# A change to a kernel

A Trainium2 kernel in raw Bass. Each change is traced through the code before it is run; then its result is given, and at the end why.

## The inputs

From the reference program:

~~~python
kernel_name = 'mk_recurrent_d1_jaxref_r4_6bab86'
~~~

The reference program's inputs, by name, type and shape:

~~~text
L0_attn_x: float32 [2, 2048, 256]
L0_attn_in_proj_w: float32 [1024, 256]
L0_attn_conv_w: float32 [512, 4]
L0_attn_conv_b: float32 [512]
L0_attn_x_proj_w: float32 [48, 512]
L0_attn_dt_proj_w: float32 [512, 16]
L0_attn_dt_proj_b: float32 [512]
L0_attn_A_log: float32 [512, 16]
L0_attn_D: float32 [512]
L0_attn_out_proj_w: float32 [256, 512]
L0_attn_mlp_w1: float32 [1024, 256]
L0_attn_mlp_w2: float32 [256, 1024]
L0_ffn_gate_w: float32 [256, 8]
L0_ffn_gate_b: float32 [8]
L0_ffn_w1: float32 [8, 256, 1024]
L0_ffn_b1: float32 [8, 1024]
L0_ffn_w2: float32 [8, 1024, 256]
L0_ffn_b2: float32 [8, 256]
~~~

## The kernel

This version passes the check below. Parts that the changes do not touch are left out, as marked.

~~~python
from contextlib import ExitStack
import concourse.bass as bass
from concourse import mybir
F32 = mybir.dt.float32
I32 = mybir.dt.int32
ALU = mybir.AluOpType
ACT = mybir.ActivationFunctionType
AX_X = mybir.AxisListType.X
P = 128
BATCH, SEQ, DM = 2, 2048, 256
DI = 2 * DM
NS = 16
RK = 16
XD = RK + 2 * NS
TAPS = 4
NE, HID = 8, 1024
BT = 512
NB = BATCH * SEQ // BT
NT = BT // P
AT = NB * NT
KC = DM // P
DC = DI // P
HC = HID // P
SLOTS = 256
UNITS = 2 * BATCH * SEQ // P + NE - 1
PAIRS = (UNITS - NE) // 2
TILES = UNITS - PAIRS
Z_ROWS = (UNITS + 3) // 4 * 4 * P
LN_EPS = 1e-5
RMS_EPS = 1.1920929e-07
P_CONVW = 0
P_CONVB = P_CONVW + DC * TAPS
P_DTB = P_CONVB + DC
P_D = P_DTB + DC
P_ALOG = P_D + DC
P_GATE = P_ALOG + NS * DC
P_XPROJ = P_GATE + KC * NE
P_END = P_XPROJ + DC * XD
W1_COLS = KC * HID + HC
NK = NB * NS * DC
NV = NK // 2
BASE_STEP = NS * DC
GROUPS = [((1,) * NS,) * 2] + [((4,) * 4,) * 2] * (NB - 2) + [((4,) * 3 + (1,) * 4, (2,) * 2 + (1,) * 12)]
HX = 5
STEPS_A = {"LOADX": 0, "XR": 7, "TR0": 11, "TR1": 13, "XD": 40, "BOUT": 42, "DT0": 44, "DT1": 46, "DT2": 48, "DT3": 50,
           "SPE": 51, "SPL": 52, "DTA0": 53, "DTU0": 55, "DTA1": 64, "DTU1": 68}
for c in range(DC):
    STEPS_A.update({"IN%d" % c: 15 + 6 * c, "CV%da" % c: 17 + 6 * c, "CV%db" % c: 18 + 6 * c, "CV%dc" % c: 19 + 6 * c,
                    "TH%d" % c: 19 + 6 * c, "SL%d" % c: 21 + 6 * c})
STEPS_C = {"YE0": 38, "YE1": 38, "LOADN": 67, "Z0": 41, "Z1": 45,
           "YE2": 70, "YE3": 70, "Z2": 71, "Z3": 73, "OUT0": 77, "OUT1": 79, "RMS": 81, "RCP": 82, "NORM": 82,
           "T10": 84, "T11": 86, "M100": 92, "M101": 95, "M102": 97, "M103": 99, "M200": 102, "M201": 104,
           "M110": 107, "M111": 109, "M112": 111, "M113": 114, "M210": 117, "M211": 119, "STORE": 121}
FIRST = """A.LOADX A.XR A.TR0 A.TR1 R.TX00 R.TX01 L.L1 L.L2 A.IN0 A.IN1 A.CV0a A.CV0b A.CV0c A.TH0 L.L3 A.IN2
 A.CV1a A.CV1b A.CV1c A.TH1 A.SL0 A.IN3 R.LG0 L.L4 A.CV2a A.CV2b A.CV2c A.TH2 A.SL1 L.L5 A.CV3a A.CV3b A.CV3c A.TH3 A.SL2 A.SL3
 L.L6 L.L7 L.ROOT L.XN A.XD A.BOUT A.DT0 A.DT1 A.DT2 A.DT3 R.TX10 R.TX11 R.LG1 A.SPE A.SPL R.TX20 R.TX21 R.LG2
 R.TX30 R.TX31 R.LG3 A.DTA0 A.DTU0 A.DTA1 A.DTU1"""
R_AT = 13
R_FIRST = 4
M_ORDER = sorted(range(TILES), key=lambda i: (i + 0.5) / PAIRS if i < PAIRS else (i - PAIRS + 0.5) / (TILES - PAIRS))
def size(i):
    return 2 if M_ORDER[i] < PAIRS else 1
def m_work(i):
    return ["UP%d" % u for u in range(2 * size(i))] + ["MT"] + ["DN%d" % r for r in range(size(i))] + ["NEXT"]
M_FROM, M_TO = 66, NK - 38
D_VECTOR = 5
D_STEPS = [{"GA": M_TO + 1 + 7 * g, "MX": M_TO + 11 + 7 * g} for g in range(5)] + [
    {"GA": NK + 2, "MX": NK + 16}, {"GA": NK + 10, "MX": NK + 36}, {"GA": NK + 16, "MX": NK + 54, "FI": NK + 59}]
COST = {"UP": 4, "MT": 1, "DN": 9, "TR": 1, "IN": 4, "XD": 8, "DT": 2, "Z": 4, "OU": 8, "T1": 1,
        "M1": 4, "M2": 8}
VECTOR_WORK = ("RO", "CV", "SL", "YE", "Z0", "Z1", "Z2", "Z3", "OU", "RC", "M1", "AD", "FI")
BETWEEN = ("CV", "YE", "OU", "M2")
LATER = {"act": {"R": 1, "M": 1, "C": 1, "A": 1}, "dve": {"M": 1, "C": 1, "A": 0}, "pool": {"Y": 1, "A": 1},
         "pe": {"Y": 4}, "sp": {"M": 2}}
def y_units():
    units, q = [], 0
    for n in range(NB):
        for sizes in GROUPS[n]:
            for size in sizes:
                units += [(q, j, size) for j in range(size)]
                q += 1
    return units
Y_UNIT = y_units()
Y_GROUPS = Y_UNIT[-1][0] + 1
LAST_UNIT = {q: v for v, (q, j, size) in enumerate(Y_UNIT)}
FIRST_UNIT = {q: v for v, (q, j, size) in enumerate(Y_UNIT) if j == 0}
def adds_before(v):
    return sum(1 for u in range(v) if Y_UNIT[u][1])
def y_buffers():
    free, table, back = [(-1, i, None) for i in range(HX)], [], []
    for v, (q, j, size) in enumerate(Y_UNIT):
        free += [e for e in back if e[0] <= 2 * v + 99]
        back = []
        free.sort(key=lambda e: e[0])
        at, buf, what = free.pop(0)
        table.append((buf, what))
        if j:
            back.append((2 * v + 4, buf, ("summed", adds_before(v) + 1)))
        if j == size - 1:
            back.append((2 * v + 6, table[FIRST_UNIT[q]][0], ("y_acc", q + 1)))
    return table
HX_OF = y_buffers()
def cost(kind, name):
    if kind == "Y":
        return 4 if name == "ACC" else 0
    if kind not in "MAC" or name[:3] in ("DTA", "DTU"):
        return 0
    return COST.get(name[:2], COST.get(name[:1], 0))
def events():
    out = [[] for _ in range(NK + 2 * BASE_STEP + 200)]
    for k in range(NK):
        out[k].append(("S", "STEP", k))
    for i in range(8):
        out[R_AT + i + (i > 3)].append(("R", "RO%d" % i, None))
    for g in range(R_FIRST, NB):
        at = R_AT - 3 * (NB - g)
        out[at] += [("R", "TX%d0" % g, None), ("R", "TX%d1" % g, None)]
        out[at + 2].append(("R", "LG%d" % g, None))
    out[R_AT + 4].append(("R", "BL", None))
    for z in range(Z_ROWS // (NT * P)):
        out[1 + z].append(("R", "ZERO", z))
    for t in range(AT):
        out[R_AT + 9 + t * 5 // 4].append(("R", "SC%d" % t, None))
    for v in range(NV):
        if Y_UNIT[v][1]:
            out[2 * v + 1].append(("Y", "ADD", v))
        if Y_UNIT[v][1] == Y_UNIT[v][2] - 1:
            out[2 * v + 1].append(("Y", "ACC", Y_UNIT[v][0]))
    for n in range(NB):
        for name, at in STEPS_C.items():
            if n == 0 and name in ("YE0", "YE1"):
                at = NS * 2 + 3
            out[n * BASE_STEP + at].append(("C", name, n))
        for name, at in STEPS_A.items():
            if n + 1 < NB:
                out[n * BASE_STEP + at].append(("A", name, n + 1))
    for g in range(NB):
        at = D_STEPS[g]
        out[at["GA"]].append(("D", "GA", g))
        for i in range(2 * NT):
            out[at["GA"] + (i * 7 // 8 if g < 5 else 0)].append(("D", "G%d" % i, g))
        out[max(at["GA"], D_STEPS[g - 2]["MX"] + 3) if g >= 2 else at["GA"]].append(("D", "LD", g))
        out[at["MX"] - 4].append(("D", "GT", g))
        out[at["MX"]] += [("D", "MX0", g), ("D", "MX1", g)]
        if g >= D_VECTOR:
            out[at["MX"]] += [("D", "AD0", g), ("D", "AD1", g)]
        fi = at.get("FI", at["MX"] + 1)
        out[fi] += [("D", "FI0", g), ("D", "FI1", g)]
        out[fi + 1].append(("D", "ST", g))
    work = [(w, t) for t in range(TILES) for w in m_work(t)]
    other = [sum(cost(kind, name) for kind, name, i in slot) for slot in out]
    total = sum(cost("M", w) for w, t in work) + sum(other[M_FROM:M_TO])
    out[M_FROM - 3].append(("R", "FETCH", None))
    out[M_FROM].append(("M", "START", None))
    spent = 0
    for k in range(M_FROM, M_TO):
        spent += other[k]
        while work and (k == M_TO - 1 or spent + cost("M", work[0][0]) / 2 < total * (k + 1 - M_FROM) / (M_TO - M_FROM)):
            spent += cost("M", work[0][0])
            out[k].append(("M", *work.pop(0)))
    rank = {kind: i for i, kind in enumerate("SRYMCAD")}
    return [(k, *e) for k, slot in enumerate(out) for e in sorted(slot, key=lambda e: rank[e[0]])]
EVENTS = events()
def steps(engine):
    later = LATER.get(engine, {})
    return [(k, e) for k, q, e in sorted((k + later.get(name[:2], later.get(kind, 0)), q, (kind, name, i))
                                         for q, (k, kind, name, i) in enumerate(EVENTS))]
def program(engine):
    return [e for k, e in steps(engine)]
PROLOGUE = [(kind, name, 0 if kind == "A" else None) for kind, name in (e.split(".") for e in FIRST.split())]
# ... lines 171 to 186 left out
def bank_uses():
    at = {engine: {event: (k, place) for place, (k, event) in enumerate(steps(engine))} for engine in ("act", "dve")}
    count, table, until = [0] * 4, {}, [(-99, b) for b in range(4)]
    def take(key):
        engine, event = reader(*key)
        read = at[engine][event][0] if event in at[engine] else PROLOGUE.index(event) - len(PROLOGUE)
        until.sort()
        bank = until.pop(0)[1]
        until.append((read, bank))
        table[key] = (bank, count[bank])
        count[bank] += 1
    for kind, name, i in PROLOGUE + program("pe"):
# ... lines 199 to 214 left out
        elif kind == "D" and name in ("GT", "MX0", "MX1"):
            take(key)
    return table
def tanh_order():
    return [e for e in program("act") if e[0] == "C" and (e[1][0] == "Z" or e[1][:2] == "M1")]
USES = bank_uses()
TANHS = tanh_order()
TANH_AT = {key: q for q, key in enumerate(TANHS)}
def mamba_moe(nc, x, params, weights, w_dt, moe1, moe2, moe_b2, gate_b, mlp, out, bc_rows, xn_rows, s_rows,
              slot_x, slot_y):
    with ExitStack() as ctx:
        def sb(name, shape, dtype=F32):
            return ctx.enter_context(nc.sbuf_tensor(name, shape, dtype))
        def sem(name):
            return ctx.enter_context(nc.semaphore(name))
# ... lines 230 to 263 left out
        dbu = sb("dbu", [P, 3, 2, BT])
        hxc = sb("hxc", [P, HX, 2, BT])
        st = sb("st", [P, AT, 6])
        mv = sb("mv", [P, AT, 2])
# ... lines 268 to 279 left out
        AE = AT * NE
# ... lines 281 to 284 left out
        GATEB, RED, STEPS, TI, EF, EO, ECMP, PLACE, SMALL = 64, 72, 104, 136, 176, 216, 256, 576, 832
# ... lines 286 to 296 left out
        zeros = xc[:, 1, 0:2, :].rearrange("p c t -> p (c t)")
        ZROWS = NT * P
        gy = [w.rearrange("p (k t d) -> p k t d", k=2, t=NT) for w in
              (w1[:, 0:KC * HID], late[:, 2 * HC * SLOTS + W1_COLS:])]
        sx = [w.rearrange("p (k t d) -> p k t d", k=2, t=NT) for w in
              (late[:, 0:HC * SLOTS], dtu[:, 0, :, :].rearrange("p c t -> p (c t)"))]
        diag = [w.rearrange("p (k t m) -> p k t m", k=2, t=NT) for w in (xs_flat, ys_flat)]
        gate_t = xdT[0:NE, :]
        b2 = xsT[0:NE, 0, :]
        state = ctx.enter_context(nc.psum_tensor("state", [P, 2, BT], F32))
        ysum = ctx.enter_context(nc.psum_tensor("ysum", [P, 2, BT], F32))
        prod = ctx.enter_context(nc.psum_tensor("prod", [P, 4, BT], F32))
        params_in = sem("params_in")
        wm_in = sem("wm_in")
        consts = sem("consts")
        full_ = [sem("full%d" % i) for i in range(4)]
        free_ = [sem("free%d" % i) for i in range(4)]
        x_in = [sem("x_in%d" % g) for g in range(NB)]
        neg_a_ready = sem("neg_a_ready")
        halved = sem("halved")
        stats = sem("stats")
        ln_root = sem("ln_root")
        xn_ready = sem("xn_ready")
        xn_out = sem("xn_out")
        zero_out = sem("zero_out")
        router = sem("router")
        router_exp = sem("router_exp")
        routed = sem("routed")
        scattered = sem("scattered")
        xa_in = sem("xa_in")
        xr_ready = sem("xr_ready")
        tap0 = sem("tap0")
        conv = sem("conv")
        tanh_c = sem("tanh_c")
        halo_kept = sem("halo_kept")
        b_out = sem("b_out")
        softplus = sem("softplus")
        ln_done = sem("ln_done")
        dt_ready = sem("dt_ready")
        dtu_ready = sem("dtu_ready")
        bb_in = [sem("bb_in%d" % i) for i in range(4)]
        cb_in = [sem("cb_in%d" % i) for i in range(4)]
        decay_ready = sem("decay_ready")
        dbu_ready = sem("dbu_ready")
        scanned = sem("scanned")
        hc_ready = sem("hc_ready")
        carried = sem("carried")
        summed = sem("summed")
        y_acc = sem("y_acc")
        y_free = sem("y_free")
        x1_in = sem("x1_in")
        z_tanh = sem("z_tanh")
        z_silu = sem("z_silu")
        squares = sem("squares")
        c_root = sem("c_root")
        c_inv = sem("c_inv")
        x1r_ready = sem("x1r_ready")
        m_tanh = sem("m_tanh")
        s_out = sem("s_out")
        w1_in = sem("w1_in")
        w2_in = sem("w2_in")
        xs_in = [sem("xs_in0"), sem("xs_in1")]
        ys_out = [sem("ys_out0"), sem("ys_out1")]
        gathered = [sem("gathered0"), sem("gathered1")]
        sx_in = [sem("sx_in0"), sem("sx_in1")]
        b2_in = sem("b2_in")
        d_diag = sem("d_diag")
        d_add = sem("d_add")
        d_gate = sem("d_gate")
        d_prod = sem("d_prod")
        stored = [sem("stored0"), sem("stored1")]
        x_t = x.rearrange("(b h t p) d -> h b p t d", b=BATCH, t=NT, p=P)
        out_t = out.rearrange("(b h t p) d -> h b p t d", b=BATCH, t=NT, p=P)
        xn_t = xn_rows.rearrange("(m p t) d -> m p (t d)", p=P, t=NT)
        s_t = s_rows.rearrange("(m p t) d -> m p (t d)", p=P, t=NT)
        def tile_rows(slots_, i):
            at = M_ORDER[i] * 2 * P if size(i) == 2 else (PAIRS + M_ORDER[i]) * P
            return slots_[at:at + size(i) * P, :].rearrange("(p r) d -> p (r d)", p=P)
        def flat3(ap):
            return ap.rearrange("p t d -> p (t d)")
        def bank(key):
            return prod[:, USES[key][0], :]
        def full(eng, key):
            b, u = USES[key]
            eng.wait_ge(full_[b], u + 1)
        def free(eng, key):
            b, u = USES[key]
            if u:
                eng.wait_ge(free_[b], u)
        def read_out(eng, key):
            b, u = USES[key]
            eng.wait_ge(free_[b], u + 1)
        def tanh_buffer(key):
            return th[:, TANH_AT[key] % 2, :]
        def tanh_free(eng, key):
            if TANH_AT[key] >= 2:
                read_out(eng, TANHS[TANH_AT[key] - 2])
        def normed(eng, g):
            eng.wait_ge(xn_ready, (g + 1) * NT)
        def is_full(key):
            return full_[USES[key][0]], 1
        def is_free(key):
            return free_[USES[key][0]], 1
        CONSTS = 15
        NORM_STEPS = 7
        neg_a = par[:, P_ALOG:P_ALOG + NS * DC]
        def x_dst(g):
            return xn_all[:, g * NT:(g + 1) * NT, :]
        def unit(v):
            return v // (2 * NS), v // NS % 2, v % NS
        def col(k):
            n, h, s = unit(k // 2)
            return s * DC + 2 * h + k % 2
        def walk(engine, do):
            for kind, name, i in PROLOGUE:
                do(kind, name, i)
            do("S", "FIRST", None)
            for kind, name, i in program(engine):
                do(kind, name, i)
        block = ctx.enter_context(nc.Block())
        @block.sync
        def _(sp):
            sp.dma_start(x_dst(0), x_t[0, 0]).then_inc(x_in[0], 16)
            sp.dma_start(par[:, :], params).then_inc(params_in, 16)
            sp.dma_start(wts[:, :], weights).then_inc(params_in, 16)
            sp.dma_start(wdt[:, :], w_dt).then_inc(params_in, 16)
            sp.dma_start(gateb, gate_b.partition_broadcast(P)).then_inc(params_in, 16)
            for g in range(1, NB):
                sp.dma_start(x_dst(g), x_t[g // 2, g % 2]).then_inc(x_in[g], 16)
            def load_first(i):
                e = sp.value_load(eid[0:1, M_ORDER[i]:M_ORDER[i] + 1], min_val=0, max_val=NE - 1)
                sp.dma_start(w1[:, :], moe1[bass.ds(e, 1)].rearrange("a p n -> p (a n)")).then_inc(w1_in, 16)
            def load_second(i):
                e = sp.value_load(eid[0:1, M_ORDER[i]:M_ORDER[i] + 1], min_val=0, max_val=NE - 1)
                sp.dma_start(w2[:, :, :].rearrange("p k n -> p (k n)"),
                             moe2[bass.ds(e, 1)].rearrange("a p n -> p (a n)")).then_inc(w2_in, 16)
            def load_rows(i):
                sp.dma_start(xs[:, i % 2, 0:size(i), :].rearrange("p r d -> p (r d)"), tile_rows(slot_x, i)).then_inc(xs_in[i % 2], 16)
            def load_b(v):
                n, h, s = unit(v)
                if h == 0 and s == 0:
                    sp.wait_ge(b_out, n * 16 + 16)
                if v >= 4:
                    sp.wait_ge(dbu_ready, v - 3)
                sp.dma_start(bb[:, v % 4, :], bc_rows[n * 2 * NS + s, :].partition_broadcast(P)).then_inc(bb_in[v % 4], 16)
            def load_c(v):
                n, h, s = unit(v)
                if h == 0 and s == 0:
                    sp.wait_ge(b_out, n * 16 + 16)
                if v >= 4:
                    sp.wait_ge(hc_ready, 2 * (v - 3))
                sp.dma_start(cb[:, v % 4, :], bc_rows[n * 2 * NS + NS + s, :].partition_broadcast(P)).then_inc(cb_in[v % 4], 16)
            def do(kind, name, i):
# ... lines 450 to 460 left out
                elif kind == "L" and name == "XN":
                    for g in range(NB):
                        normed(sp, g)
                        sp.dma_start(xn_t[g], flat3(xn_all[:, g * NT:(g + 1) * NT, :])).then_inc(xn_out, 16)
                elif kind == "R" and name == "FETCH":
                    sp.wait_ge(scattered, 16 * 2 * AT)
# ... lines 467 to 477 left out
                elif kind == "A" and name == "LOADX" and i >= 1:
# ... lines 479 to 481 left out
                    if i >= 3:
                        full(sp, ("C", "T11", i - 3))
                    sp.dma_start(flat3(xb[:, :, :]), xn_t[i]).then_inc(xa_in, 16)
                elif kind == "C" and name == "LOADN":
                    if i == 0:
                        sp.wait_ge(routed, 2)
                    else:
                        sp.wait_ge(s_out, i * 16)
                    sp.dma_start(flat3(x1[:, :, :]), xn_t[i]).then_inc(x1_in, 16)
                elif kind == "C" and name == "STORE" and i < NB - 1:
                    read_out(sp, ("C", "M200", i))
                    read_out(sp, ("C", "M210", i))
                    sp.dma_start(s_t[i], flat3(x1[:, :, :])).then_inc(s_out, 16)
                elif kind == "D" and name == "LD":
                    if i == 0:
# ... lines 497 to 504 left out
                    if i < NB - 1:
                        sp.wait_ge(s_out, 16 * (i + 1))
                        sp.dma_start(flat3(sx[i % 2][:, 0]), s_t[i]).then_inc(sx_in[i % 2], 16)
                elif kind == "D" and name == "ST":
                    read_out(sp, (kind, "MX0", i))
# ... lines 510 to 521 left out
            for b in range(2):
                sp.wait_ge(stored[b], 16 * NB // 2)
                sp.wait_ge(ys_out[b], 16 * ((TILES + 1 - b) // 2))
        @block.gpsimd
        def _(pool):
            def iota(dst, pattern, cm=0, base=0):
                nc.gpsimd.iota(dst, pattern, base=base, channel_multiplier=cm,
                               allow_small_or_imprecise_dtypes=True).then_inc(consts, 1)
            nc.gpsimd.memset(ident[:, :], 0.0).then_inc(consts, 1)
            nc.gpsimd.memset(below[:, :], 0.0).then_inc(consts, 1)
            nc.gpsimd.memset(seg, 1.0).then_inc(consts, 1)
            pool.wait_ge(consts, 3)
            nc.gpsimd.affine_select(out=ident[:, :], in_=ident[:, :], compare_op=ALU.not_equal, fill=1.0,
                                    base=0, pattern=[[-1, P]], channel_multiplier=1).then_inc(consts, 1)
            nc.gpsimd.affine_select(out=below[:, :], in_=below[:, :], compare_op=ALU.is_ge, fill=1.0,
                                    base=0, pattern=[[-1, P]], channel_multiplier=1).then_inc(consts, 1)
            nc.gpsimd.memset(seg.rearrange("p (e t) -> p e t", e=NE)[:, :, 0:1], 0.0).then_inc(consts, 1)
            nc.gpsimd.memset(ones[:, :], 1.0).then_inc(consts, 1)
            nc.gpsimd.memset(zeros, 0.0).then_inc(consts, 1)
            iota(steps, [[P, AT]])
            iota(ti[:, 0:PAIRS], [[2, PAIRS]])
            iota(ti[:, PAIRS:TILES], [[1, TILES - PAIRS]], base=2 * PAIRS)
            iota(place, [[0, AT], [-1, NE]], base=NE)
            nc.gpsimd.memset(halo[:, :, :, :], 0.0).then_inc(consts, 1)
            nc.gpsimd.memset(carry[:, :, :], 0.0).then_inc(consts, 1)
            nc.gpsimd.memset(eps[:, :], RMS_EPS).then_inc(consts, 1)
            pool.wait_ge(consts, CONSTS)
            def scatter(j):
                for k in range(2):
                    pool.indirect_dma_start(
                        out=slot_x, out_offset=bass.IndirectOffsetOnAxis(ap=slots[:, k, j:j + 1], axis=0),
                        in_=xn_all[:, j, :], in_offset=None).then_inc(scattered, 16)
            def form(v):
                n, h, s = unit(v)
                if s == 0:
                    pool.wait_ge(dtu_ready, 2 * n + h + 1)
                pool.wait_ge(bb_in[v % 4], 16 * (v // 4) + 16)
                if v >= 3:
                    pool.wait_ge(scanned, 2 * (v - 3) + 2)
                b = bb[:, v % 4, :].rearrange("p (a t) -> p a t", a=1).broadcast_to([P, 2, BT])
                nc.gpsimd.tensor_tensor(dbu[:, v % 3, :, :], dtu[:, n % 2, 2 * h:2 * h + 2, :], b,
                                        ALU.mult).then_inc(dbu_ready, 1)
            def do(kind, name, i):
                if kind == "S" and name == "STEP" and i % 2 == 0 and i // 2 + 2 < NV:
                    form(i // 2 + 2)
                elif kind == "Y" and name == "ADD":
                    to, piece = HX_OF[FIRST_UNIT[Y_UNIT[i][0]]][0], HX_OF[i][0]
                    pool.wait_ge(hc_ready, 2 * i + 2)
                    if Y_UNIT[i][1] > 1:
                        pool.wait_ge(summed, adds_before(i))
                    nc.gpsimd.tensor_tensor(hxc[:, to, :, :], hxc[:, to, :, :], hxc[:, piece, :, :],
                                            ALU.add).then_inc(summed, 1)
                elif kind == "A" and name[:3] == "DTA":
                    p, q = i % 2, int(name[3])
                    pool.wait_ge(ln_done, 2 * i + q + 1)
                    half = dt[:, (2 * i + q) % 3, :, :]
                    nc.gpsimd.tensor_tensor(half, half,
                                            dtu[:, p, 2 * q:2 * q + 2, :], ALU.add).then_inc(dt_ready, 1)
                elif kind == "A" and name[:3] == "DTU":
                    p, q = i % 2, int(name[3])
                    pool.wait_ge(dt_ready, 2 * i + q + 1)
                    read_out(pool, (kind, "IN2", i))
                    read_out(pool, (kind, "IN3", i))
                    nc.gpsimd.tensor_tensor(dtu[:, p, 2 * q:2 * q + 2, :], dt[:, (2 * i + q) % 3, :, :],
                                            xc[:, p, 2 * q:2 * q + 2, :], ALU.mult).then_inc(dtu_ready, 1)
                    if i == 0 and q == 0:
                        form(0)
                        form(1)
                elif kind == "R" and name[:2] == "SC":
                    if name == "SC0":
                        pool.wait_ge(routed, 2)
                        pool.wait_ge(zero_out, 16 * (Z_ROWS // ZROWS))
                    scatter(int(name[2:]))
                elif kind == "D" and name[0] == "G" and name[1:].isdigit():
                    g, t, k = i, int(name[1:]) // 2, int(name[1:]) % 2
                    if g == 0 and t == 0 and k == 0:
                        for b in range(2):
                            pool.wait_ge(ys_out[b], 16 * ((TILES + 1 - b) // 2))
                    if g >= 2 and t == 0 and k == 0:
                        full(pool, (kind, "MX1", g - 2))
                        if g - 2 >= D_VECTOR:
                            pool.wait_ge(d_add, 8 * (g - 2 - D_VECTOR) + 8)
                    pool.indirect_dma_start(
                        out=gy[g % 2][:, k, t, :], out_offset=None, in_=slot_y,
                        in_offset=bass.IndirectOffsetOnAxis(ap=slots[:, k, g * NT + t:g * NT + t + 1], axis=0)
                    ).then_inc(gathered[g % 2], 16)
            walk("pool", do)
        @block.scalar
        def _(act):
            act.wait_ge(stats, NORM_STEPS)
            nc.scalar.activation(roots[:, :, 0:NT], roots[:, :, 0:NT], ACT.Sqrt).then_inc(ln_root, 1)
            act.wait_ge(params_in, 64)
            nc.scalar.activation(neg_a, neg_a, ACT.Exp).then_inc(neg_a_ready, 1)
            act.wait_ge(neg_a_ready, 1)
            nc.scalar.mul(neg_a, neg_a, -1.0).then_inc(neg_a_ready, 1)
            def decay(k):
                n, h, s = unit(k // 2)
                if k % 64 == 0:
                    act.wait_ge(neg_a_ready, 2)
# ... lines 621 to 811 left out
        def _(pe):
            pe.wait_ge(params_in, 64)
            pe.wait_ge(consts, CONSTS)
            def products(dst, lhs, rhs, n):
                for k in range(n):
                    last = pe.matmul(dst, lhs(k), rhs(k), start=(k == 0), stop=(k == n - 1))
                return last
            def transposes(dst, pieces):
                for j, src in enumerate(pieces):
                    last = pe.transpose(dst[:, j * P:j * P + P], src, ident[:, :])
                return last
            def do(kind, name, i):
                key = (kind, name, i)
                if kind == "A" and key in USES:
                    p = i % 2
                    dst = bank(key)
                    if name[:2] == "TR":
                        k = int(name[2])
                        if k == 0:
                            pe.wait_ge(xr_ready, i + 1)
                        free(pe, key)
                        last = transposes(dst, [xb[:, j, k * P:k * P + P] for j in range(NT)])
                    elif name[:2] == "IN":
                        c = int(name[2])
                        if c == 0:
                            read_out(pe, (kind, "TR0", i))
                            read_out(pe, (kind, "TR1", i))
                        free(pe, key)
                        last = products(dst, lambda k: w_in[:, k, c * P:c * P + P], lambda k: xrT[:, p, k, :], KC)
                    elif name[:2] == "XD":
                        read_out(pe, (kind, "IN2", i))
                        read_out(pe, (kind, "IN3", i))
                        free(pe, key)
                        last = products(dst[0:XD, :], lambda c: par[:, P_XPROJ + c * XD:P_XPROJ + c * XD + XD],
                                        lambda c: xc[:, p, c, :], DC)
                    else:
                        c = int(name[2])
                        if c == 0:
                            read_out(pe, (kind, "XD", i))
                        free(pe, key)
                        last = pe.matmul(dst, wdt[:, c * P:c * P + P], xdT[0:RK, :], start=True, stop=True)
                    last.then_inc(*is_full(key))
                elif kind == "Y" and name == "ACC":
                    v = LAST_UNIT[i]
                    first = FIRST_UNIT[i] % NS == 0
                    if first and v >= NS:
                        pe.wait_ge(y_free, 2 * (v // NS))
                    if Y_UNIT[v][1]:
                        pe.wait_ge(summed, adds_before(v) + 1)
                    else:
                        pe.wait_ge(hc_ready, 2 * v + 2)
                    for c in range(2):
                        last = pe.matmul(ysum[:, c, :], ident[:, :], hxc[:, HX_OF[FIRST_UNIT[i]][0], c, :], start=first,
                                         stop=v % NS == NS - 1)
                    last.then_inc(y_acc, 1)
                elif kind == "R" and name[:2] == "TX":
                    g, k = int(name[2]), int(name[3])
                    normed(pe, g)
                    free(pe, key)
                    transposes(bank(key), [xn_all[:, g * NT + j, k * P:k * P + P] for j in range(NT)]).then_inc(*is_full(key))
                elif kind == "R" and name[:2] == "LG":
                    g = int(name[2])
                    for k in range(KC):
                        read_out(pe, ("R", "TX%d%d" % (g, k), None))
                    key = ("R", "LG", None)
                    if g == 0:
                        free(pe, key)
                    for t in range(g * NT, g * NT + NT):
                        j = t - g * NT
                        last = products(bank(key)[:, t * NE:t * NE + NE], lambda k: xnT[g % 2][:, k, j * P:j * P + P],
                                        lambda k: par[:, P_GATE + k * NE:P_GATE + k * NE + NE], KC)
                    if g == NB - 1:
                        last.then_inc(*is_full(key))
                elif kind == "R" and name == "BL":
                    pe.wait_ge(router, 18)
                    free(pe, key)
                    pe.matmul(bank(key)[:, 0:AE], below[:, :], sel, start=True, stop=True)
                    pe.matmul(bank(key)[:, AE:2 * AE], ones[:, :], sel, start=True, stop=True).then_inc(*is_full(key))
                elif kind == "C" and name[:2] == "M2":
                    q, r = int(name[2]), int(name[3])
                    key = (kind, "M2%d0" % q, i)
                    if r == 0:
                        read_out(pe, (kind, "M1%d2" % q, i))
                        read_out(pe, (kind, "M1%d3" % q, i))
                        free(pe, key)
                    last = products(bank(key)[:, r * DM:r * DM + DM], lambda k: hid[:, 1, k, r * P:r * P + P],
                                    lambda k: wm2[:, k, :], HC)
                    if r == 1:
                        last.then_inc(*is_full(key))
                elif kind == "C" and key in USES:
                    p = i % 2
                    dst = bank(key)
                    if name[0] == "Z":
                        c = int(name[1]) + DC
                        free(pe, key)
                        last = products(dst, lambda k: w_in[:, k, c * P:c * P + P], lambda k: xrT[:, p, k, :], KC)
# ... lines 908 to 1003 left out
        def _(dve):
            count = [0]
            def norm_step(ins):
                count[0] += 1
                ins.then_inc(stats, 1)
                dve.wait_ge(stats, count[0])
            def token_stats(g):
                dve.wait_ge(x_in[g], 16)
                for t in range(NT):
                    last = nc.vector.bn_stats(st[:, g * NT + t, :], xn_all[:, g * NT + t, :])
                norm_step(last)
                for t in range(NT):
                    last = nc.vector.bn_aggr(mv[:, g * NT + t, :], st[:, g * NT + t, :])
                norm_step(last)
            def norm_roots(a, b):
                norm_step(nc.vector.tensor_scalar(ms[:, a:b], mv[:, a:b, 1], LN_EPS, None, ALU.add))
                norm_step(nc.vector.reciprocal(roots[:, 0, a:b], ms[:, a:b]))
                norm_step(nc.vector.tensor_tensor(ms[:, a:b], mv[:, a:b, 1], roots[:, 0, a:b], ALU.mult))
                norm_step(nc.vector.tensor_scalar(ms[:, a:b], ms[:, a:b], RMS_EPS, None, ALU.add))
                norm_step(nc.vector.reciprocal(roots[:, 1, a:b], ms[:, a:b]))
            def norm(a, b):
                for t in range(a, b):
                    nc.vector.tensor_scalar(xn_all[:, t, :], xn_all[:, t, :], mv[:, t, 0:1], roots[:, 0, t:t + 1],
                                            ALU.subtract, ALU.mult).then_inc(xn_ready, 1)
# ... lines 1028 to 1035 left out
            def step(ins):
                done[0] += 1
                ins.then_inc(router, 1)
                dve.wait_ge(router, done[0])
            def by_te(a):
                return a.rearrange("p (t e) -> p t e", e=NE)
            def over_e(a, n=AT):
                return a.rearrange("p (t a) -> p t a", a=1).broadcast_to([P, n, NE])
            def over_t(a, n=AT):
                return a.rearrange("p (a e) -> p a e", a=1).broadcast_to([P, n, NE])
# ... lines 1046 to 1048 left out
            def route(piece):
                LG, BL = ("R", "LG", None), ("R", "BL", None)
                if piece == 0:
                    full(dve, LG)
                    step(nc.vector.tensor_tensor(by_te(lg), by_te(bank(LG)[:, 0:AE]), over_t(gateb), ALU.add))
                    step(nc.vector.tensor_reduce(red, by_te(lg), AX_X, ALU.max))
                    step(nc.vector.tensor_tensor(by_te(lg), by_te(lg), over_e(red), ALU.subtract))
                    dve.sem_inc(*is_free(LG))
                elif piece == 1:
                    dve.wait_ge(router_exp, 1)
                    step(nc.vector.tensor_reduce(red, by_te(lg), AX_X, ALU.add))
                    step(nc.vector.reciprocal(red, red))
                    step(nc.vector.tensor_tensor(by_te(prob), by_te(lg), over_e(red), ALU.mult))
                elif piece in (2, 3):
                    mask, left = ((m0, prob), (m1, rank))[piece - 2]
                    best = gates[:, piece - 2, :]
                    if piece == 3:
                        step(nc.vector.scalar_tensor_tensor(out=rank, in0=m0, scalar=-2.0, in1=prob, op0=ALU.mult,
                                                            op1=ALU.add))
# ... lines 1068 to 1071 left out
                    step(nc.vector.tensor_tensor(by_te(mask), by_te(place), over_e(red), ALU.is_equal))
                    if piece == 3:
                        step(nc.vector.tensor_tensor(sel, m0, m1, ALU.add))
                elif piece == 4:
                    full(dve, BL)
                    step(nc.vector.tensor_copy(tot.rearrange("p (e t) -> p e t", e=NE),
                                               bank(BL)[:, AE:2 * AE].rearrange("p (t e) -> p e t", e=NE)))
                    step(nc.vector.tensor_tensor_scan(incl, seg, tot, 0.0, ALU.mult, ALU.add))
                    step(nc.vector.tensor_tensor(c3, counts, steps.rearrange("p (a f) -> p a f", a=1).broadcast_to([P, NE, AT]),
                                                 ALU.is_gt))
                elif piece == 5:
                    step(nc.vector.tensor_reduce(n_units, c3, AX_X, ALU.add))
                    step(nc.vector.tensor_reduce(n_pairs, c3[:, :, 1:AT:2], AX_X, ALU.add))
# ... lines 1085 to 1089 left out
                    step(nc.vector.tensor_tensor_scan(odd_end, ones[:, 0:NE], n_odd, odd_from, ALU.mult, ALU.add))
                    step(nc.vector.tensor_tensor(odd_off, odd_end, n_units, ALU.subtract))
                    step(nc.vector.scalar_tensor_tensor(out=pair_more, in0=n_pairs, scalar=-2.0, in1=pair_end, op0=ALU.mult,
                                                        op1=ALU.add))
                    step(nc.vector.tensor_tensor(pair_more, pair_more, odd_off, ALU.subtract))
                    step(nc.vector.tensor_scalar(pair_more, pair_more, float(P), None, ALU.mult))
                    step(nc.vector.tensor_scalar(odd_off, odd_off, float(P), None, ALU.mult))
                    step(nc.vector.tensor_scalar(limit, n_pairs, float(2 * P), None, ALU.mult))
                    step(nc.vector.tensor_tensor(incl, incl, tot, ALU.subtract))
                elif piece == 6:
                    step(nc.vector.tensor_tensor(by_te(slotf), by_te(bank(BL)[:, 0:AE]), incl.rearrange("p (e t) -> p t e", e=NE),
                                                 ALU.add))
                    dve.sem_inc(*is_free(BL))
                    step(nc.vector.tensor_tensor(by_te(rank), by_te(slotf), over_t(limit), ALU.is_lt))
                    step(nc.vector.tensor_tensor(by_te(rank), by_te(rank), over_t(pair_more), ALU.mult))
                    step(nc.vector.tensor_tensor(by_te(slotf), by_te(slotf), over_t(odd_off), ALU.add))
                    step(nc.vector.tensor_tensor(slotf, slotf, rank, ALU.add))
                    step(nc.vector.tensor_tensor(m0, m0, slotf, ALU.mult))
                    step(nc.vector.tensor_tensor(m1, m1, slotf, ALU.mult))
                    step(nc.vector.tensor_reduce(red, by_te(m0), AX_X, ALU.add))
                    step(nc.vector.tensor_copy(slots[:, 0, :], red))
                    step(nc.vector.tensor_reduce(red, by_te(m1), AX_X, ALU.add))
                    step(nc.vector.tensor_copy(slots[:, 1, :], red))
                elif piece == 7:
                    e3 = ecmp.rearrange("p (t e) -> p t e", e=NE)
                    step(nc.vector.tensor_tensor(e3, over_e(ti, TILES), over_t(pair_end, TILES), ALU.is_ge))
                    step(nc.vector.tensor_reduce(ef, e3, AX_X, ALU.add))
                    step(nc.vector.tensor_tensor(e3, over_e(ti, TILES), over_t(odd_end, TILES), ALU.is_ge))
                    step(nc.vector.tensor_reduce(eo, e3, AX_X, ALU.add))
                    step(nc.vector.tensor_scalar(eo, eo, float(-NE), None, ALU.add))
                    step(nc.vector.scalar_tensor_tensor(out=eo, in0=ef, scalar=float(NE), in1=eo, op0=ALU.is_ge, op1=ALU.mult))
                    step(nc.vector.tensor_tensor(ef, ef, eo, ALU.add))
                    step(nc.vector.tensor_scalar(ef, ef, float(NE - 1), None, ALU.min))
                    step(nc.vector.tensor_tensor(gmat[:, :], sel, prob, ALU.mult))
                    nc.vector.tensor_copy(eid[:, :], ef).then_inc(routed, 1)
                    dve.wait_ge(routed, 1)
                    dve.sem_inc(routed, 1)
            owed = []
            def product():
                if not owed:
                    return
                k = owed.pop()
                v, c = k // 2, k % 2
                buf, what = HX_OF[v]
                if c == 0:
                    dve.wait_ge(cb_in[v % 4], 16 * (v // 4) + 16)
                    if what and what[0] == "summed":
                        dve.wait_ge(summed, what[1])
                    elif what:
                        dve.wait_ge(y_acc, what[1])
                dve.wait_ge(scanned, k + 1)
                nc.vector.tensor_tensor(hxc[:, buf, c, :], state[:, c, :], cb[:, v % 4, :],
                                        ALU.mult).then_inc(hc_ready, 1)
            def do(kind, name, i):
                if kind == "S":
                    chore(kind, name, i)
                elif kind == "L" or name[:2] in VECTOR_WORK or name in ("M201", "M211"):
                    if name[:2] not in BETWEEN:
                        product()
                    chore(kind, name, i)
                    product()
            def chore(kind, name, i):
                if kind == "L":
                    if name == "ROOT":
                        norm_roots(NT, AT)
                    elif name == "XN":
                        dve.wait_ge(ln_root, 2)
                        norm(NT, AT)
                    else:
                        token_stats(int(name[1]))
                elif kind == "R" and name[:2] == "RO":
                    route(int(name[2]))
                elif kind == "S" and name == "STEP":
                    product()
                    k, v = i, i // 2
                    n, h, s = unit(v)
                    c = k % 2
                    if s == 0 and c == 0 and h == 0 and n >= 2:
                        dve.wait_ge(carried, (n - 1) * BASE_STEP)
                    dve.wait_ge(decay_ready, k + 1)
                    dve.wait_ge(dbu_ready, v + 1)
                    nc.vector.tensor_tensor_scan(state[:, c, :], state[:, c, :], dbu[:, v % 3, c, :],
                                                 carry[:, n % 2, col(k):col(k) + 1], ALU.mult, ALU.add
                                                 ).then_inc(scanned, 1)
                    owed.append(k)
                elif kind == "A":
                    p = i % 2
                    if name[:2] == "CV":
                        c, k = int(name[2]), "abc".index(name[3])
                        acc = bank((kind, "IN%d" % c, i))
                        dve.wait_ge(tap0, 2 * (i * DC + c + 1))
                        if k:
                            dve.wait_ge(conv, (i * DC + c) * (TAPS - 1) + k)
                        w = par[:, P_CONVW + c * TAPS + k:P_CONVW + c * TAPS + k + 1]
                        nc.vector.scalar_tensor_tensor(out=acc, in0=xpad[:, c % 2, k:k + BT], scalar=w, in1=acc,
# ... lines 1185 to 1195 left out
                elif kind == "C":
                    p = i % 2
                    key = (kind, name, i)
                    if name[:2] == "YE":
                        c = int(name[2])
                        dve.wait_ge(y_acc, Y_UNIT[(2 * i + c // 2) * NS + NS - 1][0] + 1)
                        nc.vector.scalar_tensor_tensor(out=xc[:, p, c, :], in0=xc[:, p, c, :],
                                                       scalar=par[:, P_D + c:P_D + c + 1], in1=ysum[:, c % 2, :],
# ... lines 1204 to 1274 left out
def kernel(**inputs):
# ... lines 1276 to 1278 left out
    def a(name):
        return np.asarray(inputs[name])
    def rows(m):
        k = m.shape[0] // P
        return m.reshape(k, P, -1).transpose(1, 0, 2).reshape(P, -1)
# ... lines 1284 to 1300 left out
    args = [nc.dram_tensor(k, v.shape, F32, kind="ExternalInput").ap() for k, v in arrays.items()]
    out = nc.dram_tensor("out", (BATCH * SEQ, DM), F32, kind="ExternalOutput").ap()
    def scratch(name, shape):
        return nc.dram_tensor(name, shape, F32, kind="Internal").ap()
# ... lines 1305 to 1310 left out
~~~

## The check

Each version is built for the chip and then run in the instruction-level simulator with its race detector on. The run must end, and the outputs must be finite and agree with the reference within bounds. A version can fail by a data race, a semaphore race, a deadlock, NaN or inf, wrong values, a read of memory that it has not written, or a refusal by the build. The simulator fills memory that was never written with NaN and refuses most reads of bytes that still belong to an earlier tile.

## Change 1, to the kernel above

~~~diff
--- before.py
+++ after.py
@@ -41,7 +41,8 @@
 NV = NK // 2
 BASE_STEP = NS * DC
 GROUPS = [((1,) * NS,) * 2] + [((4,) * 4,) * 2] * (NB - 2) + [((4,) * 3 + (1,) * 4, (2,) * 2 + (1,) * 12)]
-HX = 5
+HX = 7
+ADDED = 8
 STEPS_A = {"LOADX": 0, "XR": 7, "TR0": 11, "TR1": 13, "XD": 40, "BOUT": 42, "DT0": 44, "DT1": 46, "DT2": 48, "DT3": 50,
            "SPE": 51, "SPL": 52, "DTA0": 53, "DTU0": 55, "DTA1": 64, "DTU1": 68}
 for c in range(DC):
@@ -70,8 +71,8 @@
         "M1": 4, "M2": 8}
 VECTOR_WORK = ("RO", "CV", "SL", "YE", "Z0", "Z1", "Z2", "Z3", "OU", "RC", "M1", "AD", "FI")
 BETWEEN = ("CV", "YE", "OU", "M2")
-LATER = {"act": {"R": 1, "M": 1, "C": 1, "A": 1}, "dve": {"M": 1, "C": 1, "A": 0}, "pool": {"Y": 1, "A": 1},
-         "pe": {"Y": 4}, "sp": {"M": 2}}
+LATER = {"act": {"R": 1, "M": 1, "C": 1, "A": 1}, "dve": {"M": 1, "C": 1, "A": 0}, "pool": {"Y": 3, "A": 1},
+         "pe": {"Y": 8}, "sp": {"M": 2}}
 def y_units():
     units, q = [], 0
     for n in range(NB):
@@ -84,8 +85,6 @@
 Y_GROUPS = Y_UNIT[-1][0] + 1
 LAST_UNIT = {q: v for v, (q, j, size) in enumerate(Y_UNIT)}
 FIRST_UNIT = {q: v for v, (q, j, size) in enumerate(Y_UNIT) if j == 0}
-def adds_before(v):
-    return sum(1 for u in range(v) if Y_UNIT[u][1])
 def y_buffers():
     free, table, back = [(-1, i, None) for i in range(HX)], [], []
     for v, (q, j, size) in enumerate(Y_UNIT):
@@ -95,9 +94,9 @@
         at, buf, what = free.pop(0)
         table.append((buf, what))
         if j:
-            back.append((2 * v + 4, buf, ("summed", adds_before(v) + 1)))
+            back.append((2 * v + ADDED, buf, ("summed", v)))
         if j == size - 1:
-            back.append((2 * v + 6, table[FIRST_UNIT[q]][0], ("y_acc", q + 1)))
+            back.append((2 * v + ADDED + 2, table[FIRST_UNIT[q]][0], ("y_acc", q + 1)))
     return table
 HX_OF = y_buffers()
 def cost(kind, name):
@@ -341,7 +340,7 @@
         scanned = sem("scanned")
         hc_ready = sem("hc_ready")
         carried = sem("carried")
-        summed = sem("summed")
+        summed = [sem("summed%d" % i) for i in range(4)]
         y_acc = sem("y_acc")
         y_free = sem("y_free")
         x1_in = sem("x1_in")
@@ -393,6 +392,9 @@
                 read_out(eng, TANHS[TANH_AT[key] - 2])
         def normed(eng, g):
             eng.wait_ge(xn_ready, (g + 1) * NT)
+        def sum_made(eng, v):
+            q = Y_UNIT[v][0]
+            eng.wait_ge(summed[q % 4], 16 * sum(1 for u in range(v + 1) if Y_UNIT[u][0] % 4 == q % 4 and Y_UNIT[u][1]))
         def is_full(key):
             return full_[USES[key][0]], 1
         def is_free(key):
@@ -568,9 +570,9 @@
                     to, piece = HX_OF[FIRST_UNIT[Y_UNIT[i][0]]][0], HX_OF[i][0]
                     pool.wait_ge(hc_ready, 2 * i + 2)
                     if Y_UNIT[i][1] > 1:
-                        pool.wait_ge(summed, adds_before(i))
-                    nc.gpsimd.tensor_tensor(hxc[:, to, :, :], hxc[:, to, :, :], hxc[:, piece, :, :],
-                                            ALU.add).then_inc(summed, 1)
+                        sum_made(pool, i - 1)
+                    pool.dma_start(flat3(hxc[:, to, :, :]), flat3(hxc[:, piece, :, :]), accum_op=ALU.add
+                                   ).then_inc(summed[Y_UNIT[i][0] % 4], 16)
                 elif kind == "A" and name[:3] == "DTA":
                     p, q = i % 2, int(name[3])
                     pool.wait_ge(ln_done, 2 * i + q + 1)
@@ -857,7 +859,7 @@
                     if first and v >= NS:
                         pe.wait_ge(y_free, 2 * (v // NS))
                     if Y_UNIT[v][1]:
-                        pe.wait_ge(summed, adds_before(v) + 1)
+                        sum_made(pe, v)
                     else:
                         pe.wait_ge(hc_ready, 2 * v + 2)
                     for c in range(2):
@@ -1134,7 +1136,7 @@
                 if c == 0:
                     dve.wait_ge(cb_in[v % 4], 16 * (v // 4) + 16)
                     if what and what[0] == "summed":
-                        dve.wait_ge(summed, what[1])
+                        sum_made(dve, what[1])
                     elif what:
                         dve.wait_ge(y_acc, what[1])
                 dve.wait_ge(scanned, k + 1)
~~~

### Trace

1. The diff, hunk by hunk.
- `HX = 5` becomes 7 and `ADDED = 8` is new: `hxc` is `[P, HX, 2, BT]`.
- `LATER`: pool "Y" goes 1 to 3, PE "Y" goes 4 to 8: places of ADD and ACC in those queues.
- `adds_before` is removed. `y_buffers` records the unit `v` and new release times.
- `summed` becomes four semaphores.
- `sum_made` is new: a wait on `summed[q % 4]`, in sixteens.
- ADD becomes an accumulating `pool.dma_start` from `hxc[piece]` into `hxc[to]`, incrementing by 16.
- The PE and DVE waits use `sum_made`.

2. Operand legality. Both sides are `flat3(hxc[:, x, :, :])`, shape [128, 2, 512] flattened to [128, 1024], contiguous within a partition, F32 to F32, SBUF to SBUF. The Trainium skill (DMA: Bandwidth & Descriptors) ties per-element accumulate to SWDGE, issued from GpSimd, which is the queue used. There is no cast and no PSUM. Partitions come from dim 0, and each destination element is named once. `flat3` is defined in the outer function. No printed use of `adds_before` or of the scalar `summed` remains.

3. Space. `hxc` grows from 5*4096 = 20480 to 28672 bytes per partition, so 8192 more. Many allocations are left out, so the total cannot be formed. This stays a residual risk only. Three more semaphores are small against the 256 on the core, of which some are reserved.

4. Buffer table. Does `free.pop(0)` ever run dry or hand out a live buffer? The block n=0 has 32 groups of size 1: unit v is returned at 2v+10. Units 0..6 take the seven new buffers, unit 7 takes unit 0's with ("y_acc", 1), and unit 31 takes unit 24's. At n=1, unit 32 takes unit 25's (60) and 33 takes 26's (62). Unit 33 is returned at 74, 34 at 76, 35 at 78, and the first (32's) at 2*35+10 = 80. Unit 38 takes 31's (72), and unit 39 takes 33's (74) with ("summed", 33). One release falls every two time units, so unit v waits either for the sum of v-6 or for the `y_acc` of the group that ended at v-7.
The tail: 235 gives 478, its first gives 480, 236..239 give 482..488, 241 gives 490 and its first 492, 243 gives 494 and 496, 244 gives 498. The spacing holds through the size-2 groups, and only the current group's first is ever withheld.

5. Data order around one add, unit 34 (j=2). Pool waits `hc_ready` 70, so DVE has written the piece and the first buffer. Then `sum_made(pool, 33)` waits 16 on its class if it is the first group of that class. The skill's warning that an accumulate holds nothing between read and write is met: the second accumulate on `to` is issued only after the full count of the first. For j=1 no earlier accumulate touches `to` in this group, and the preceding user of those bytes was waited for by DVE before the first product.
DVE overwrites the piece of 33 at unit 39, after `sum_made(dve, 33)`. PE reads `to` after `sum_made(pe, LAST_UNIT)`. DVE reuses `to` after `y_acc` q+1. Every read and write pair has an edge.

6. Can two DMAs be in flight on one semaphore, so that a wait is met by a mixture? Groups q and q+4 share one. Pool does not itself wait for the last add of q before the first add of q+4. Take q ending at unit 35: q+4 starts at 48 and its first add is unit 49, waiting `hc_ready` 100. DVE product of unit 42 (= 35+7) already waited `y_acc` of q, and PE raised that after `sum_made(pe, 35)`. So 16 full increments landed before add 49 is issued. In the tail, group Q ends at 235, and the size-2 groups are Q+5 and Q+6. Their class mates Q+1 and Q+2 are size 1 with no adds, and the previous adders are Q-3 and Q-2, ending at 223 and 227, whose `y_acc` is waited at 230 and 234, before 241. The count in `sum_made` includes exactly the adds of the class up to v. Adjacent groups use different semaphores.

7. Deadlock on pool. ADD v sits at 2v+4, before STEP 2v+4 with `form(v+4)`. Earlier in the queue is `form(v+3)`, needing `scanned` 2v+2. ADD v needs product v, which DVE runs by step 2v+2. Product v waits sum v-6, whose ADD sits at 2v-8 in pool; everything before it there needs scans up to v-6. The dependence always points backwards.

8. Deadlock through PE. ACC of last unit v moved to 2v+9. A DVE product of unit u that needs `y_acc` of u-7 finds PE at 2(u-7)+9 = 2u-5, against DVE at 2u+1. The passing version had 2(u-5)+5 = 2u-5, the same slack.

9. YE is tighter. For n=0, YE0 is placed at 35, so DVE 36, waiting for unit 15's ACC, now at PE step 39. DVE may stall there. Does any PE entry before that ACC need DVE work beyond YE? ACC 15 needs `hc_ready` 32, product of k=31, done by DVE step 32. PE entries of steps 34..39: IN3 of block 1 is at 33, XD at 40, Z0 at 41, BL at 17, M work starts at 66. Only ACC 13 and 14 lie between, needing less. ACC 16 with its `y_free` wait is at 41, after. No cycle.

10. For n>=1, YE0 is at DVE 64n+39 and the ACC at PE 64n+39, sorted ahead of later events. PE entries just before: M200 of block n-1 at 64n+38, which needs M102 and M103 read at DVE 64n+34 and 64n+36, already passed. MoE entries take about 221 banks in 408 steps. IN3's bank is released by SL3 at DVE 64n+39, after YE0; would MoE work at or before 38 take it? `until.sort()` hands out the earliest read first, and at half a take per step others free at 36..38. `bank_uses` and the SP placements are partly left out, so this rests on the sorted choice. YE2 at 64n+71 meets ACC at 64n+71, and PE entries of 64n+64..70 from C and A are absent. At the end, block 7: PE 519, DVE 519, MX of g=4 at 512 read at 513, GT of g=5 at 524: clear.

11. Bank tables depend on act and dve `steps` and on the PE order of bank takers; the "Y" shift touches only ACC, which takes no `prod` bank, so that table is unchanged.

12. Weighing. The riskiest new access is the accumulating DMA into `hxc[to]`; `sum_made(pool, i - 1)` and the PE `sum_made(pe, v)` close it, and the DVE wait on `y_acc` separates groups sharing a semaphore. Space (8 KiB more) and the tighter YE placement remain as unproved risks, with no printed line making either a fault. The forecast is a pass.

Verdict before the run: it passes the check (chance of passing: 76 in 100).

### Result

The version passed the check.

## Why change 1 passed

A near version failed with a semaphore race:

~~~text
SemaphoreRace: Pool (I-2858) increments semaphore 154:summed from 48 to 64 and is not ordered after PE (I-8371)'s wait for it >= 48, which can be met by Pool (I-2850) (incremented it to 48) and also by this update: on hardware the wait may pass after either.
~~~

From that version to this one (the hunks that bear on the fault; 4 others are left out):

~~~diff
--- before.py
+++ after.py
@@ -342,5 +341,5 @@
         hc_ready = sem("hc_ready")
         carried = sem("carried")
-        summed = sem("summed")
+        summed = [sem("summed%d" % i) for i in range(4)]
         y_acc = sem("y_acc")
         y_free = sem("y_free")
@@ -394,4 +393,7 @@
         def normed(eng, g):
             eng.wait_ge(xn_ready, (g + 1) * NT)
+        def sum_made(eng, v):
+            q = Y_UNIT[v][0]
+            eng.wait_ge(summed[q % 4], 16 * sum(1 for u in range(v + 1) if Y_UNIT[u][0] % 4 == q % 4 and Y_UNIT[u][1]))
         def is_full(key):
             return full_[USES[key][0]], 1
@@ -569,6 +571,7 @@
                     pool.wait_ge(hc_ready, 2 * i + 2)
                     if Y_UNIT[i][1] > 1:
-                        pool.wait_ge(summed, 16 * adds_before(i))
-                    pool.dma_start(flat3(hxc[:, to, :, :]), flat3(hxc[:, piece, :, :]), accum_op=ALU.add).then_inc(summed, 16)
+                        sum_made(pool, i - 1)
+                    pool.dma_start(flat3(hxc[:, to, :, :]), flat3(hxc[:, piece, :, :]), accum_op=ALU.add
+                                   ).then_inc(summed[Y_UNIT[i][0] % 4], 16)
                 elif kind == "A" and name[:3] == "DTA":
                     p, q = i % 2, int(name[3])
@@ -857,5 +860,5 @@
                         pe.wait_ge(y_free, 2 * (v // NS))
                     if Y_UNIT[v][1]:
-                        pe.wait_ge(summed, 16 * adds_before(v) + 16)
+                        sum_made(pe, v)
                     else:
                         pe.wait_ge(hc_ready, 2 * v + 2)
@@ -1134,5 +1137,5 @@
                     dve.wait_ge(cb_in[v % 4], 16 * (v // 4) + 16)
                     if what and what[0] == "summed":
-                        dve.wait_ge(summed, 16 * what[1])
+                        sum_made(dve, what[1])
                     elif what:
                         dve.wait_ge(y_acc, what[1])
~~~

The easiest place to break was the completion count. The Trainium skill says that two in-flight DMAs sharing a semaphore can meet a wait together before the first has landed.

In the near version every add raises the one `summed` by 16, and PE waits `16 * adds_before(v) + 16`. For group 32 (units 32 to 35) that is 48. The fourth add, by count unit 37, has j = 1, so it waits only `hc_ready` 76. Nothing orders it after PE's wait, or after the landing of the third add, which that wait counts. By count, I-2850 and I-2858 are likely the adds of units 35 and 37.

Now `summed[Y_UNIT[i][0] % 4]` separates neighbours: unit 37 raises `summed[1]`, while PE's wait for unit 35 is on `summed[0]`. Inside a group `sum_made(pool, i - 1)` holds each add until the last has landed. The next user of `summed[0]` is group 36, first add unit 49, which waits `hc_ready` 100. DVE's product of unit 42 comes before that and had waited `y_acc` 33, raised by PE after its 48.

The rule comes from the message and a skill page. The kernel before change 1 used one Pool compute increment per add.

The trace in hindsight. The forecast was right. Step 6 decided it: it asked whether a mixture of DMAs could meet a wait and closed it through units 42 and 49 and through the tail. Step 10 is false where it says "MX of g=4 at 512 read at 513". `M_TO + 11 + 7 * g` with M_TO = 474 gives 513, and FI follows at 514. Both still precede 519, so the conclusion stands. Step 6 also writes "16 full increments landed" where the three adds of a group bring 48; its ordering holds. Steps 10 and 11 rested partly on the left-out parts of `bank_uses`, and step 3 on unseen allocations. The pass settles the doubts on space and on YE stalling in the simulator; a chip run is not run.

To carry over. When a compute step becomes a DMA counted on a shared semaphore, check for each wait that the next increment of that semaphore is ordered after the wait or after the full landing it counts.
